# A change to a kernel

A Trainium2 kernel in Tile for eight cores. Each change is traced through the code before it is run; then its result is given, and at the end why.

## The inputs

From the reference program:

~~~python
kernel_name = 'mk_conv_attn_hybrid_d2_conv_nchw768_r4_b6fe8a'
~~~

The reference program's inputs, by name, type and shape, before any split over the cores:

~~~text
x: bfloat16 [4, 192, 16, 16]
L0_conv_w1: bfloat16 [2, 8, 24, 24]
L0_conv_b1: bfloat16 [2, 8, 24]
L0_conv_w2: bfloat16 [2, 8, 24, 24]
L0_conv_b2: bfloat16 [2, 8, 24]
L1_attn_w_qkv: bfloat16 [192, 576]
L1_attn_b_qkv: bfloat16 [576]
L1_attn_w_proj: bfloat16 [192, 192]
L1_attn_b_proj: bfloat16 [192]
L1_ffn_w_gate: bfloat16 [192, 16]
L1_ffn_expert_bias: bfloat16 [16]
L1_ffn_wg: bfloat16 [16, 192, 384]
L1_ffn_wu: bfloat16 [16, 192, 384]
L1_ffn_wd: bfloat16 [16, 384, 192]
L1_ffn_swg: bfloat16 [192, 384]
L1_ffn_swu: bfloat16 [192, 384]
L1_ffn_swd: bfloat16 [384, 192]
~~~

## The kernel

This version passes the check below.

~~~python
import ml_dtypes
import numpy as np
import concourse.bass as bass
from concourse import mybir
F32 = mybir.dt.float32
BF = mybir.dt.bfloat16
FP = mybir.dt.float16
ALU = mybir.AluOpType
ACT = mybir.ActivationFunctionType
AX = mybir.AxisListType
LAM = 0.01
MODES = ((0, 64), (64, 128), (112, 144))
def input_shard_spec():
    return {"x": (("core_a", "core_b"), None, None, None)}
def _dft():
    j = np.arange(16)
    mh, mw = np.repeat(j, 16), np.tile(j, 16)
    kh, kw = np.repeat(j, 9), np.tile(np.arange(9), 16)
    ph = 2 * np.pi * ((np.outer(kh, mh) + np.outer(kw, mw)) % 16) / 16
    wt = np.where((kw == 0) | (kw == 8), 1.0, 2.0)[:, None]
    fr, fi = np.cos(ph) / 16, -np.sin(ph) / 16
    gr, gi = wt * np.cos(ph) / 16, -wt * np.sin(ph) / 16
    ft = np.concatenate([fr, fi], 0).T.reshape(128, 2, 288)
    g = np.stack([gr, gi], 0).reshape(2, 144, 64, 4).transpose(0, 1, 3, 2)
    gt = np.zeros((128, 3, 4, 64))
    for k, (m0, m1) in enumerate(MODES):
        n = m1 - m0
        for r in range(2):
            gt[r * n : r * n + n, k] = g[r, m0:m1]
            if k == 2:
                gt[r * n : r * n + MODES[1][1] - m0, k] = 0.0
    return ft.reshape(128, 576).astype(np.float16), gt.reshape(128, 768).astype(np.float16)
def _consts():
    c = np.zeros((128, 340), np.float32)
    c[:, 0:128] = np.eye(128)
    for b in range(4):
        c[24 * b : 24 * b + 24, 128 + 24 * b : 152 + 24 * b] = 1.0
    c[:, 224:320] = -c[:, 128:224]
    c[:, 320:336] = np.arange(16)
    c[:, 336:340] = np.repeat(np.eye(4), 32, axis=0)
    return c.astype(ml_dtypes.bfloat16)
SEL = 1024
def _dispatch_consts():
    return (np.triu(np.ones((128, 128)), 1) - SEL * np.eye(128)).astype(np.float16)
SEGS = (
    (0, 0, 0, 0, 128, 0),
    (1, 2, 3, 64, 192, 0),
    (0, 1, 1, 64, 192, 0),
    (1, 1, 2, 0, 128, 0),
    (1, 0, 0, 128, 192, 0),
    (1, 0, 1, 0, 64, 64),
    (0, 2, 2, 128, 192, 0),
    (0, 2, 3, 0, 64, 64),
)
def kernel(tc, ins, outs):
    nc = tc.nc
    PE, V, A, G, S = nc.tensor, nc.vector, nc.scalar, nc.gpsimd, nc.sync
    ET = mybir.EngineType
    out = outs[0]
    ft_np, g_np = _dft()
    ft_d = nc.inline_tensor(ft_np, name="ft_const")
    g_d = nc.inline_tensor(g_np, name="g_const")
    c_d = nc.inline_tensor(_consts(), name="b_const")
    e_d = nc.inline_tensor(_dispatch_consts(), name="d_const")
    with tc.sbuf_pool(name="main", bufs=1) as sb, tc.sbuf_pool(name="wk", bufs=2) as wk, tc.psum_pool(name="ps", bufs=6) as ps, tc.psum_pool(name="pf", bufs=1) as pf:
        def bank(shape, dt, name):
            return ps.tile(shape, dt, name=name, tag="bank")
        bankA = pf.tile([128, 512], F32, name="bankA")
        bankB = pf.tile([128, 512], F32, name="bankB")
        xr = sb.tile([128, 2, 192], BF, name="xr")
        ft = sb.tile([128, 2, 288], FP, name="ft")
        cst = sb.tile([128, 340], BF, name="cst")
        w1p = sb.tile([96, 4, 24], BF, name="w1p")
        w2p = sb.tile([96, 4, 24], BF, name="w2p")
        w1bd = sb.tile([97, 3, 2, 96], BF, name="w1bd")
        w2bd = sb.tile([97, 3, 2, 96], BF, name="w2bd")
        gc = sb.tile([128, 3, 4, 64], FP, name="gc")
        wqkv = sb.tile([97, 2, 576], BF, name="wqkv")
        wpA = sb.tile([128, 192], BF, name="wpA")
        wpB = sb.tile([65, 192], BF, name="wpB")
        wgt = sb.tile([64, 3, 16], BF, name="wgt")
        ebr = sb.tile([128, 16], BF, name="ebr")
        row = lambda ap: ap.rearrange("(u f) -> u f", u=1)
        S.dma_start(out=ft[:], in_=ft_d[:, :].rearrange("p (q k) -> p q k", q=2))
        A.dma_start(out=xr[:], in_=ins["x"].rearrange("b c h w -> (b c h w)").rearrange("(p q c) -> p q c", p=128, q=2))
        with nc.allow_non_contiguous_dma("small"):
            S.dma_start(out=w1p[:], in_=ins["L0_conv_w1"].rearrange("r (h n) i o -> (n i) (r h) o", h=2))
            S.dma_start(out=cst[:], in_=c_d[:, :])
            S.dma_start(out=w2p[:], in_=ins["L0_conv_w2"].rearrange("r (h n) i o -> (n i) (r h) o", h=2))
        S.dma_start(out=w1bd[96:97, 1:3, :, :].rearrange("u r h p -> u (r h p)"), in_=row(ins["L0_conv_b1"].rearrange("r n o -> (r n o)")))
        S.dma_start(out=w2bd[96:97, 1:3, :, :].rearrange("u r h p -> u (r h p)"), in_=row(ins["L0_conv_b2"].rearrange("r n o -> (r n o)")))
        cum = sb.tile([128, 128], FP, name="cum")
        wsgu = sb.tile([128, 1152], BF, name="wsgu")
        wsd = sb.tile([128, 3, 192], BF, name="wsd")
        wgu = sb.tile([128, 16, 3, 384], BF, name="wgu")
        wda = sb.tile([128, 16, 576], BF, name="wda")
        ogu = sb.tile([128, 8, 3, 384], BF, name="ogu")
        oda = sb.tile([128, 8, 576], BF, name="oda")
        def load_gu(k, u):
            src = ins["L1_ffn_" + ("wg", "wu")[u]][4 * k : 4 * k + 4]
            S.dma_start(out=wgu[64 * u : 64 * u + 64, 4 * k : 4 * k + 4].rearrange("p e q f -> p e (q f)"), in_=src.rearrange("e (p q) f -> p e (q f)", q=3))
        def load_d(k):
            S.dma_start(out=wda[:, 4 * k : 4 * k + 4, :], in_=ins["L1_ffn_wd"][4 * k : 4 * k + 4].rearrange("e (p q) f -> p e (q f)", p=128))
        load_gu(0, 0)
        S.dma_start(out=gc[:], in_=g_d[:, :].rearrange("p (k i g) -> p k i g", k=3, i=4))
        S.dma_start(out=wqkv[0:96], in_=ins["L1_attn_w_qkv"].rearrange("(p q) f -> p q f", q=2))
        S.dma_start(out=wqkv[96:97, 0, :], in_=row(ins["L1_attn_b_qkv"]))
        load_gu(0, 1)
        S.dma_start(out=wpA[:], in_=ins["L1_attn_w_proj"][0:128, :])
        S.dma_start(out=wpB[0:64], in_=ins["L1_attn_w_proj"][128:192, :])
        S.dma_start(out=wpB[64:65, :], in_=row(ins["L1_attn_b_proj"]))
        load_d(0)
        S.dma_start(out=wgt[:], in_=ins["L1_ffn_w_gate"].rearrange("(p q) f -> p q f", q=3))
        S.dma_start(out=ebr[:], in_=row(ins["L1_ffn_expert_bias"]).to_broadcast([128, 16]))
        load_gu(1, 0)
        S.dma_start(out=cum[:], in_=e_d[:, :])
        S.dma_start(out=wsgu[0:64], in_=ins["L1_ffn_swg"].rearrange("(p q) f -> p (q f)", p=64))
        S.dma_start(out=wsgu[64:128], in_=ins["L1_ffn_swu"].rearrange("(p q) f -> p (q f)", p=64))
        S.dma_start(out=wsd[:], in_=ins["L1_ffn_swd"].rearrange("(p q) f -> p q f", p=128))
        load_gu(1, 1)
        for k in (2, 3):
            load_gu(k, 0)
            load_gu(k, 1)
        for k in (1, 2, 3):
            load_d(k)
        ident, iota = cst[:, 0:128], cst[:, 320:336]
        mine = [sb.tile([96, 128], BF, name=f"mine{q}") for q in range(2)]
        with tc.manual_schedule(engines={ET.PE, ET.Activation, ET.DVE, ET.Pool}):
            wz = sb.tile([128, 256], FP, name="wz")
            V.memset(wz[:], 0.0)
            scratch = [bankB]
            def spin(cols):
                while cols > 0:
                    n = min(256, cols)
                    PE.matmul(scratch[0][:, 0:n], wz[:, 0:128], wz[:, 0:n], start=True, stop=True)
                    cols -= n
            nlam = sb.tile([128, 1], F32, name="nlam")
            eps5 = sb.tile([128, 1], F32, name="eps5")
            dmy = sb.tile([1, 8], F32, name="dmy")
            V.memset(eps5[:], 1e-5)
            V.memset(nlam[:], -LAM)
            A.activation(dmy[0:1, 0:1], eps5[0:1, :], ACT.Sqrt)
            vhalf = V.snap(V.partition_id() % 2)
            xs = [sb.tile([97, 288], FP, name=f"xs{h}") for h in range(2)]
            o1s = [sb.tile([97, 288], FP, name=f"o1s{h}") for h in range(2)]
            for h in range(2):
                G.memset(xs[h][96:97, :], 1.0)
            for h in range(2):
                G.memset(o1s[h][96:97, 0:144], 1.0)
            o2s = [sb.tile([128, 192], FP, name=f"o2s{k}") for k in range(3)]
            hT = sb.tile([97, 2, 256], FP, name="hT")
            oTA = sb.tile([128, 128], FP, name="oTA")
            oTB = sb.tile([65, 128], FP, name="oTB")
            G.memset(hT[96:97, 0, :], 1.0)
            G.memset(oTB[64:65, :], 1.0)
            vs = sb.tile([128, 2, 12, 17], FP, name="vs")
            G.memset(vs[:, :, :, 16:17], 1.0)
            identh = sb.tile([128, 128], FP, name="identh")
            blk = lambda ap: ap.rearrange("p (b o) -> p b o", b=4)
            msk, nmsk = blk(cst[0:96, 128:224]), blk(cst[0:96, 224:320])
            bcw = lambda w, r, h: w[:, 2 * r + h, :].unsqueeze(1).to_broadcast([96, 4, 24])
            for h in range(2):
                for r in range(2):
                    V.tensor_tensor(out=blk(w1bd[0:96, 2 * r, h, :]), in0=bcw(w1p, r, h), in1=msk, op=ALU.mult)
                G.tensor_tensor(out=blk(w1bd[0:96, 1, h, :]), in0=bcw(w1p, 1, h), in1=nmsk, op=ALU.mult)
            for h in range(2):
                for r in range(2):
                    G.tensor_tensor(out=blk(w2bd[0:96, 1 + r, h, :]), in0=bcw(w2p, r, h), in1=msk, op=ALU.mult)
                G.tensor_tensor(out=blk(w2bd[0:96, 0, h, :]), in0=bcw(w2p, 1, h), in1=nmsk, op=ALU.mult)
            nidt = sb.tile([128, 128], BF, name="nidt")
            nident = nidt[:, :]
            wqk = sb.tile([97, 2, 832], BF, name="wqk")
            for q in range(2):
                kk = 97 - q
                G.memset(wqk[0:kk, q, :], 0.0)
                G.tensor_copy(wqk[0:kk, q, 0:768].rearrange("p (h d) -> p h d", d=32)[:, :, 0:16], wqkv[0:kk, q, 0:384].rearrange("p (h d) -> p h d", d=16))
            G.tensor_scalar_mul(nident, ident, -1.0)
            qk = sb.tile([128, 4, 384], FP, name="qk")
            spin(3072)
            xps = [bank([96, 288], F32, f"xps{h}") for h in range(2)]
            for h in range(2):
                for q in range(2):
                    PE.matmul(xps[h][:], xr[:, q, 96 * h : 96 * h + 96], ft[:, q, :], start=(q == 0), stop=(q == 1))
            A.copy(xs[0][0:96, :], xps[0][:])
            V.tensor_copy(xs[1][0:96, :], xps[1][:])
            V.tensor_copy(identh[:], ident)
            o1ps = [bank([96, 288], F32, f"o1ps{h}") for h in range(2)]
            for h in range(2):
                PE.matmul(o1ps[h][:, 0:144], w1bd[0:97, 1, h, :], xs[h][0:97, 144:288], start=True, stop=False, skip_group_check=True)
                PE.matmul(o1ps[h][:, 144:288], w1bd[0:97, 2, h, :], xs[h][0:97, 0:144], start=False, stop=False, skip_group_check=True)
                PE.matmul(o1ps[h][:], w1bd[0:96, 0, h, :], xs[h][0:96, :], start=False, stop=True, skip_group_check=True)
            A.activation(o1s[0][0:96, :], o1ps[0][:], ACT.Relu)
            V.tensor_scalar_max(o1s[1][0:96, :], o1ps[1][:], 0.0)
            tps = bankA[:, 0:384].rearrange("p (s c) -> p s c", s=2)
            tdst = lambda s: tps[s[5] : s[5] + s[4] - s[3], s[0], :].rearrange("p (g j) -> p j g", j=3)[:, s[1], :]
            for n, sg in enumerate(SEGS):
                PE.matmul(tdst(sg), xr[:, sg[2] % 2, sg[3] : sg[4]], ident.rearrange("p (g a) -> p a g", a=2)[:, sg[2] // 2, :], start=(n == 0), stop=False, skip_group_check=True)
            o2ps = [bank([2 * (m1 - m0), 192], F32, f"o2ps{k}") for k, (m0, m1) in enumerate(MODES)]
            for k, (m0, m1) in enumerate(MODES):
                n = m1 - m0
                for h in range(2):
                    for c in range(2):
                        for r in range(2):
                            kk = 97 - c
                            PE.matmul(
                                o2ps[k][n * r : n * r + n, 96 * h : 96 * h + 96], o1s[h][0:kk, 144 * c + m0 : 144 * c + m1], w2bd[0:kk, 1 + r - c, h, :],
                                start=(h == 0 and c == 0), stop=(h == 1 and c == 1), skip_group_check=True, tile_position=(0, n * r),
                            )
            tb = wk.tile([128, 192], FP, name="ssb")
            tcc = wk.tile([128, 192], FP, name="ssc")
            ta = [wk.tile([128, 192], F32, name=f"ssa{k}") for k in range(2)]
            V.tensor_scalar_min(ta[0][:], o2ps[0][:], -LAM)
            V.scalar_tensor_tensor(out=o2s[0][:], in0=o2ps[0][:], scalar=LAM, in1=ta[0][:], op0=ALU.max, op1=ALU.add)
            A.activation(tb[:], o2ps[1][:], ACT.Relu, bias=nlam[:])
            A.activation(tcc[:], o2ps[1][:], ACT.Relu, bias=nlam[:], scale=-1.0)
            V.tensor_scalar_min(ta[1][0:64, :], o2ps[2][:], -LAM)
            V.tensor_sub(o2s[1][:], tb[:], tcc[:])
            V.scalar_tensor_tensor(out=o2s[2][0:64, :], in0=o2ps[2][:], scalar=LAM, in1=ta[1][0:64, :], op0=ALU.max, op1=ALU.add)
            spin(768)
            for k, (m0, m1) in enumerate(MODES):
                for n, sg in enumerate(SEGS):
                    kk = 2 * (m1 - m0)
                    PE.matmul(tdst(sg), o2s[k][0:kk, sg[3] : sg[4]], gc[0:kk, k, sg[2], :], start=False, stop=(k == 2 and n == 7), skip_group_check=True)
            st = wk.tile([128, 2, 6], F32, name="st")
            mv = wk.tile([128, 2, 2], F32, name="mv")
            hn = sb.tile([128, 2, 192], FP, name="hn")
            src = [tps[:, bass.ds(vhalf, 1), :], tps[:, bass.ds(1 - vhalf, 1), :]]
            for s in range(2):
                V.bn_stats(out=st[:, s, :], in_=src[s].rearrange("p a c -> p (a c)"))
            rs = wk.tile([128, 2, 1], F32, name="rs1")
            for s in range(2):
                V.bn_aggr(out=mv[:, s, :], in_=st[:, s, :])
                A.activation(rs[:, s, :], mv[:, s, 1:2], ACT.Sqrt, bias=eps5[:])
            A.activation(dmy[0:1, 1:2], eps5[0:1, :], ACT.Exp)
            for i in range(2):
                V.reciprocal(rs[:, i, :], rs[:, i, :])
            for i in range(2):
                V.tensor_scalar(out=hn[:, i : i + 1, :], in0=src[i], scalar1=mv[:, i, 0:1], scalar2=rs[:, i, 0:1], op0=ALU.subtract, op1=ALU.mult)
            thi = sb.tile([128, 192], FP, name="thi")
            tlo = sb.tile([128, 192], FP, name="tlo")
            spin(3072)
            hTp = [bank([96, 256], FP, f"hTp{q}") for q in range(2)]
            for i in range(2):
                for q in range(2):
                    PE.transpose(hTp[q][:, 128 * i : 128 * i + 128], hn[:, i, :].rearrange("p (c q) -> p q c", q=2)[:, q, :], identh[:])
            V.tensor_copy(hT[0:96, 0, :], hTp[0][:])
            A.copy(hT[0:96, 1, :], hTp[1][:])
            spin(512)
            scratch[0] = bankB[:, 256:512]
            h0 = (0, 4, 8, 10)
            win = lambda chunk, kk, col: wqk[0:kk, chunk, 2 * col : 2 * col + 128]
            for t in range(4):
                xp = bank([128, 384], F32, f"qk{t}")
                for c0, c1, col in ((0, 128, 0), (128, 384, 192)):
                    rhs = hT[:, :, 0 : c1 - c0]
                    PE.matmul(xp[:, c0:c1], win(0, 97, col + 16 * h0[t]), rhs[0:97, 0, :], start=(c0 == 0), stop=False, skip_group_check=True)
                    PE.matmul(xp[:, c0:c1], win(1, 96, col + 16 * h0[t]), rhs[0:96, 1, :], start=False, stop=(c0 > 0), skip_group_check=True)
                if t == 1:
                    A.copy(qk[:, t, :], xp[:])
                else:
                    V.tensor_copy(qk[:, t, :], xp[:])
            qs, ks = qk[:, :, 0:128], qk[:, :, 128:384]
            units = [(i, 0, 1, i, 4 + i) for i in range(4)] + [(i, 2, 3, 8 + i, 10 + i) for i in range(2)]
            mx = sb.tile([128, 12], BF, name="mx")
            stp, pt = {}, {}
            def score_t(us):
                for u in us:
                    stp[u] = bank([128, 2, 2, 128], F32, f"stp{u}")
                    pt[u] = wk.tile([128, 2, 2, 128], BF, name="pt", bufs=6)
                for a in range(2):
                    for kc in range(2):
                        for u in us:
                            score_block(stp[u][:], u, a, kc, start=(a == 0 and kc == 0))
                for u in us:
                    A.activation(pt[u][:], stp[u][:], ACT.Exp, scale=0.25)
            def score_block(dst, u, a, kc, start):
                t, p0 = units[u][1 + a], 32 * units[u][0]
                PE.matmul(
                    dst[:, a, kc, :], ks[p0 : p0 + 16, t, 128 * kc : 128 * kc + 128], qs[p0 : p0 + 16, t, :],
                    start=start, stop=(a == 1 and kc == 1), skip_group_check=True, tile_position=(p0, 0),
                )
            def shifted(u):
                rows, cols = bankA[:, :].rearrange("p (a k) -> p a k", a=2), bankA[:, :].rearrange("p (a k t) -> p a k t", a=2, k=2)
                for a in range(2):
                    i, t, p0 = units[u][0], units[u][1 + a], 32 * units[u][0]
                    PE.matmul(rows[:, a, :], qs[p0 : p0 + 16, t, :], ks[p0 : p0 + 16, t, :], start=True, stop=True, tile_position=(p0, 0))
                V.tensor_reduce(out=mx[:, 2 * u : 2 * u + 2], in_=rows, axis=AX.X, op=ALU.max)
                for a in range(2):
                    PE.matmul(
                        cols[:, a, :, :], mx[:, 2 * u + a : 2 * u + a + 1].to_broadcast([128, 128]), nident.unsqueeze(1).to_broadcast([128, 2, 128]),
                        start=(a == 0), stop=False, skip_group_check=True,
                    )
                for a in range(2):
                    for kc in range(2):
                        score_block(cols, u, a, kc, start=False)
                A.activation(pt[u][:], cols, ACT.Exp, scale=0.25)
            def weighted(us):
                for u in us:
                    for a in range(2):
                        h = units[u][3 + a]
                        for kc in range(2):
                            PE.matmul(ops[h // 8][:, h % 8, :], pt[u][:, a, kc, :], vs[:, kc, h, :], start=(kc == 0), stop=(kc == 1))
            sq = sb.tile([128, 4, 384], BF, name="sq")
            nm = wk.tile([128, 1], BF, name="nm")
            nmx = wk.tile([1, 1], F32, name="nmx")
            safe = wk.tile([1, 1], mybir.dt.int32, name="safe")
            for t in range(2):
                G.tensor_tensor(out=sq[:, t, :], in0=qk[:, t, :], in1=qk[:, t, :], op=ALU.mult)
            V.tensor_tensor(out=sq[:, 2:4, :], in0=qk[:, 2:4, :], in1=qk[:, 2:4, :], op=ALU.mult)
            iom, ioo = sb.tile([128, 32], FP, name="iom"), sb.tile([128, 256], FP, name="ioo")
            jobs, ones = sb.tile([128, 8, 16], FP, name="jobs"), sb.tile([128, 16], FP, name="ones")
            G.iota(iom[:], [[1, 32]], base=-SEL, channel_multiplier=0, allow_small_or_imprecise_dtypes=True)
            G.iota(ioo[:], [[1, 256]], base=32 - SEL, channel_multiplier=0, allow_small_or_imprecise_dtypes=True)
            G.iota(jobs[:], [[1, 8], [0, 16]], base=0, channel_multiplier=0, allow_small_or_imprecise_dtypes=True)
            G.memset(ones[:], 1.0)
            score_t((0, 1, 2, 3))
            vps = bank([128, 2, 192], F32, "vps")
            for s in range(2):
                PE.matmul(vps[:, s, :], hT[0:97, 0, 128 * s : 128 * s + 128], wqkv[0:97, 0, 384:576], start=True, stop=False)
                PE.matmul(vps[:, s, :], hT[0:96, 1, 128 * s : 128 * s + 128], wqkv[0:96, 1, 384:576], start=False, stop=True)
            V.tensor_copy(vs[:, :, :, 0:16], vps[:].rearrange("p s (h d) -> p s h d", h=12))
            spin(512)
            score_t((4, 5))
            ops = [bankB[:, 0:136].rearrange("p (h d) -> p h d", h=8), None]
            npb = bank([128, 512], F32, "nps")
            nps = npb[:, 0:48].rearrange("p (n h) -> p n h", n=12)
            for n in range(12):
                PE.matmul(nps[:, n, :], sq[:, n // 3, 128 * (n % 3) : 128 * (n % 3) + 128], cst[:, 336:340], start=(n == 0), stop=(n == 11), skip_group_check=True)
            V.tensor_reduce(out=nm[:], in_=npb[:, 0:48], axis=AX.X, op=ALU.max)
            V.tensor_copy(thi[:].unsqueeze(1), src[0])
            spin(512)
            weighted((0,))
            nmT = bank([1, 128], BF, "nmT")
            PE.transpose(nmT[:], nm[:], ident)
            V.tensor_reduce(out=nmx[:], in_=nmT[:], axis=AX.X, op=ALU.max)
            V.tensor_scalar(out=safe[:], in0=nmx[:], scalar1=300.0, scalar2=None, op0=ALU.is_le)
            on = sb.tile([128, 12, 16], FP, name="on")
            onf = on[:].rearrange("p h d -> p (h d)")
            rec = wk.tile([128, 12, 1], F32, name="rec")
            ops[1] = bank([128, 4, 17], F32, "opsB")
            oTp = [bank([128, 128], FP, "oTpA"), bank([64, 128], FP, "oTpB")]
            pps = bank([128, 192], F32, "pps")
            def reciprocals(part):
                V.reciprocal(rec[:, 8 * part : 8 * part + 8 - 4 * part], ops[part][:, :, 16:17])
            def normalize(part):
                h0_, n = 8 * part, 8 - 4 * part
                V.tensor_tensor(out=on[:, h0_ : h0_ + n, :], in0=ops[part][:, :, 0:16], in1=rec[:, h0_ : h0_ + n].to_broadcast([128, n, 16]), op=ALU.mult)
            def residual():
                PE.matmul(pps[:], identh[:], thi[:], start=True, stop=False)
                PE.matmul(pps[:], identh[:], tlo[:], start=False, stop=False)
            weighted((1,))
            spin(256)
            weighted((2,))
            scratch[0] = npb[:, 256:512]
            weighted((3,))
            reciprocals(0)
            normalize(0)
            V.tensor_sub(tlo[:].unsqueeze(1), src[0], thi[:].unsqueeze(1))
            spin(512)
            small = nc.values_load(safe[0:1, 0:1], min_val=0, max_val=1, skip_runtime_bounds_check_because="the result of a comparison")
            weighted((4,))
            weighted((5,))
            spin(192)
            PE.transpose(oTp[0][:], onf[:, 0:128], identh[:])
            reciprocals(1)
            V.tensor_copy(oTA[:], oTp[0][:])
            normalize(1)
            residual()
            spin(256)
            PE.transpose(oTp[1][:], onf[:, 128:192], identh[:])
            PE.matmul(pps[:], oTA[:], wpA[:], start=False, stop=False)
            V.tensor_copy(oTB[0:64, :], oTp[1][:])
            spin(512)
            PE.matmul(pps[:], oTB[:], wpB[:], start=False, stop=True)
            with tc.If(small < 1, preferred_fallthrough_block=False):
                for u in range(6):
                    shifted(u)
                weighted(range(6))
                for part in range(2):
                    reciprocals(part)
                    normalize(part)
                PE.transpose(oTp[0][:], onf[:, 0:128], identh[:])
                PE.transpose(oTp[1][:], onf[:, 128:192], identh[:])
                V.tensor_copy(oTA[:], oTp[0][:])
                V.tensor_copy(oTB[0:64, :], oTp[1][:])
                residual()
                PE.matmul(pps[:], oTA[:], wpA[:], start=False, stop=False)
                PE.matmul(pps[:], oTB[:], wpB[:], start=False, stop=True)
            scratch[0] = bankA
            A.activation(dmy[0:1, 2:3], eps5[0:1, :], ACT.Sqrt)
            ts = sb.tile([128, 192], FP, name="ts")
            h2 = sb.tile([128, 192], FP, name="h2")
            h2x = sb.tile([128, 3, 2, 64], FP, name="h2x")
            h2c = lambda q: h2x[:, q].rearrange("p d c -> p (d c)")
            st2 = wk.tile([128, 6], F32, name="st2")
            mv2 = wk.tile([128, 1, 2], F32, name="mv2")
            V.bn_stats(out=st2[:], in_=pps[:])
            V.bn_aggr(out=mv2[:, 0, :], in_=st2[:])
            xc = sb.tile([128, 192], FP, name="xc")
            rs2 = wk.tile([128, 1], F32, name="rs2")
            V.tensor_scalar(out=xc[:], in0=pps[:], scalar1=mv2[:, 0, 0:1], scalar2=None, op0=ALU.subtract)
            A.activation(rs2[:], mv2[:, 0, 1:2], ACT.Sqrt, bias=eps5[:])
            A.activation(dmy[0:1, 3:4], eps5[0:1, :], ACT.Silu)
            V.reciprocal(rs2[:], rs2[:])
            thirds = lambda t: t.rearrange("p (c q) -> p q c", q=3)
            V.tensor_scalar(out=h2[:], in0=xc[:], scalar1=rs2[:], scalar2=None, op0=ALU.mult)
            G.tensor_copy(h2x[:], thirds(h2[:]).unsqueeze(2).to_broadcast([128, 3, 2, 64]))
            spin(1280)
            xcT = sb.tile([64, 3, 128], FP, name="xcT")
            xcTp = bank([64, 3, 128], FP, "xcTp")
            for q in range(3):
                PE.transpose(xcTp[:, q, :], thirds(xc[:])[:, q, :], identh[:])
            spin(256)
            V.tensor_copy(xcT[:], xcTp[:])
            h2T = sb.tile([128, 3, 128], FP, name="h2T")
            h2Tp = bank([128, 3, 128], FP, "h2Tp")
            for q in range(3):
                for d in range(2):
                    PE.transpose(h2Tp[64 * d : 64 * d + 64, q, :], thirds(h2[:])[:, q, :], identh[:], tile_position=(0, 64 * d))
            A.copy(ts[:], pps[:])
            yT = [bankB[0:96, 0:128], bankA[0:96, 0:128]]
            comb = sb.tile([128, 16], FP, name="comb")
            m8 = wk.tile([128, 8], F32, name="m8")
            i8 = wk.tile([128, 8], mybir.dt.uint32, name="i8")
            dl = wk.tile([128, 1], F32, name="dl")
            th = wk.tile([128, 1], F32, name="th")
            w2 = wk.tile([128, 2], F32, name="w2")
            oh = wk.tile([128, 2, 16], FP, name="oh")
            lpt = bank([128, 512], F32, "lps")
            lps = lpt[:, 0:16]
            V.tensor_copy(h2T[:], h2Tp[:])
            spin(256)
            for q in range(3):
                PE.matmul(lps, xcT[:, q, :], wgt[:, q, :], start=(q == 0), stop=(q == 2), skip_group_check=True)
            lg = wk.tile([128, 16], F32, name="lg")
            V.scalar_tensor_tensor(out=lg[:], in0=lps, scalar=rs2[:], in1=ebr[:], op0=ALU.mult, op1=ALU.add)
            V.max(out=m8[:], in_=lg[:])
            V.max_index(out=i8[:], in_max=m8[:], in_values=lg[:])
            V.tensor_tensor(out=oh[:], in0=iota.unsqueeze(1).to_broadcast([128, 2, 16]), in1=i8[:, 0:2].unsqueeze(2).to_broadcast([128, 2, 16]), op=ALU.is_equal)
            V.tensor_sub(dl[:], m8[:, 0:1], m8[:, 1:2])
            spin(512)
            sg_, pn = bank([128, 3, 128], F32, "gs"), bank([128, 2, 16], F32, "pn")
            hgp = {g: bank([128, 3, 128], F32, f"hgp{g}") for g in range(2)}
            su_ = bank([128, 3, 128], F32, "us")
            for m in range(3):
                for q in range(3):
                    for r, dst in ((0, sg_), (1, su_)):
                        wv = wsgu[:, :].rearrange("p (q c i) -> p q i c", q=3, i=3)
                        PE.matmul(dst[:, m, :], wv[64 * r : 64 * r + 64, q, m, :], h2T[64 * r : 64 * r + 64, q, :], start=(q == 0), stop=(q == 2), tile_position=(64 * r, 0))
            ssg = wk.tile([128, 3, 128], BF, name="ssg")
            sat = wk.tile([128, 3, 128], BF, name="sat")
            A.activation(th[:], dl[:], ACT.Tanh, scale=0.5)
            A.activation(ssg[:], sg_[:], ACT.Silu)
            for j in range(2):
                PE.matmul(pn[:, 0, :], cum[:], oh[:, j, :], start=(j == 0), stop=False, skip_group_check=True)
            for j in range(2):
                PE.matmul(pn[:, 1, :], ones[:, 0:1].to_broadcast([128, 128]), oh[:, j, :], start=False, stop=(j == 1), skip_group_check=True)
            disp = sb.tile([128, 24, 32], FP, name="disp")
            hgs = sb.tile([128, 6, 3, 128], FP, name="hgs")
            dispf = disp[:].rearrange("p e s -> p (e s)")
            def slots(g, pos, n=1):
                V.tensor_tensor(
                    out=disp[:, 4 * g : 4 * g + 4 * n, :], in0=pos[:, 0, 4 * g : 4 * g + 4 * n].unsqueeze(2).to_broadcast([128, 4 * n, 32]),
                    in1=iom[:].unsqueeze(1).to_broadcast([128, 4 * n, 32]), op=ALU.is_equal,
                )
            def copy(engine, dst, src):
                (A.copy if engine is A else V.tensor_copy)(dst, src)
            def gather(g, engine=A):
                if g not in hgp:
                    hgp[g] = bank([128, 3, 128], F32, f"hgp{g}")
                for q in range(3):
                    PE.matmul(hgp[g][:, q, :], h2c(q), dispf[:, 128 * g : 128 * g + 128], start=(q == 0), stop=(q == 2), skip_group_check=True)
                if g == 0:
                    A.copy(hgs[:, 0, 0], hgp[0][:, 0])
                    A.copy(hgs[:, 0, 1:3], hgp[0][:, 1:3])
                else:
                    copy(engine, hgs[:, g], hgp[g][:])
            x1, x2, x3, xb, xd, xo, xt = [wk.tile([128, 16], F32, name=f"x{i}") for i in range(7)]
            pnc = wk.tile([128, 2, 16], F32, name="pnc")
            eb = wk.tile([1, 8, 16], F32, name="eb")
            ef = wk.tile([1, 8], F32, name="ef")
            nb = wk.tile([1, 1], mybir.dt.int32, name="nb")
            ei = wk.tile([1, 8], mybir.dt.int32, name="ei")
            cmb0 = wk.tile([128, 16], F32, name="cmb0")
            xp2 = wk.tile([128, 2, 16], F32, name="xp2")
            os2 = wk.tile([128, 2, 1], F32, name="os2")
            slots(0, pn)
            V.tensor_copy(pnc[:], pn[:])
            V.tensor_scalar(out=x1[:], in0=pn[:, 1, :], scalar1=32.5, scalar2=None, op0=ALU.is_gt)
            slots(1, pnc)
            V.scalar_tensor_tensor(out=x2[:], in0=pnc[:, 1, :], scalar=64.5, in1=x1[:], op0=ALU.is_gt, op1=ALU.add)
            slots(2, pnc, 2)
            V.scalar_tensor_tensor(out=x3[:], in0=pnc[:, 1, :], scalar=96.5, in1=x2[:], op0=ALU.is_gt, op1=ALU.add)
            V.tensor_scalar(out=xt[:], in0=pnc[:, 0, :], scalar1=32.0 - SEL, scalar2=-2048.0, op0=ALU.is_lt, op1=ALU.mult)
            V.tensor_tensor_scan(out=xb[:], data0=ones[:], data1=x3[:], initial=0.0, op0=ALU.mult, op1=ALU.add)
            V.tensor_tensor(out=eb[:], in0=xb[0:1, :].unsqueeze(1).to_broadcast([1, 8, 16]), in1=jobs[0:1], op=ALU.is_le)
            V.tensor_sub(xd[:], xb[:], x3[:])
            V.tensor_copy(nb[:], xb[0:1, 15:16])
            V.tensor_reduce(out=ef[:], in_=eb[:], axis=AX.X, op=ALU.add)
            V.scalar_tensor_tensor(out=xo[:], in0=xd[:], scalar=32.0, in1=pnc[:, 0, :], op0=ALU.mult, op1=ALU.add)
            V.tensor_scalar_min(ei[:], ef[:], 15.0)
            V.tensor_add(xo[:], xo[:], xt[:])
            V.tensor_tensor(out=xp2[:], in0=oh[:], in1=xo[:].unsqueeze(1).to_broadcast([128, 2, 16]), op=ALU.mult)
            V.tensor_reduce(out=os2[:].rearrange("p a b -> p (a b)"), in_=xp2[:], axis=AX.X, op=ALU.add)
            dw = sb.tile([128, 24, 32], FP, name="dw")
            dwf = dw[:].rearrange("p e s -> p (e s)")
            od = wk.tile([128, 256], FP, name="od")
            ow = [wk.tile([128, 256], FP, name=f"ow{k}") for k in range(2)]
            G.tensor_scalar(out=w2[:, 0:1], in0=th[:], scalar1=0.5, scalar2=0.5, op0=ALU.mult, op1=ALU.add)
            G.tensor_scalar(out=w2[:, 1:2], in0=th[:], scalar1=-0.5, scalar2=0.5, op0=ALU.mult, op1=ALU.add)
            cmb1 = wk.tile([128, 16], F32, name="cmb1")
            for k, dst in enumerate((cmb0, cmb1)):
                G.tensor_scalar(out=dst[:], in0=oh[:, k, :], scalar1=w2[:, k : k + 1], scalar2=None, op0=ALU.mult)
            G.tensor_tensor(out=comb[:], in0=cmb0[:], in1=cmb1[:], op=ALU.add)
            def over_disp(n):
                V.tensor_scalar(out=od[:, 128 * n : 128 * n + 128], in0=ioo[:, 128 * n : 128 * n + 128], scalar1=os2[:, 0, :], scalar2=None, op0=ALU.is_equal)
                V.scalar_tensor_tensor(
                    out=dispf[:, 512 + 128 * n : 640 + 128 * n], in0=ioo[:, 128 * n : 128 * n + 128], scalar=os2[:, 1, :],
                    in1=od[:, 128 * n : 128 * n + 128], op0=ALU.is_equal, op1=ALU.add,
                )
            at, aT, yg, sgs = {}, {}, {}, {}
            pwT = sb.tile([128, 6, 128], FP, name="pwT")
            def gu(g, j):
                return wgu[:, 4 * g + j] if g < 4 else ogu[:, 4 * g + j - 16]
            def wdn(g, j):
                return wda[:, 4 * g + j] if g < 4 else oda[:, 4 * g + j - 16]
            def block_expert(j, engine):
                return nc.values_load(ei[0:1, j : j + 1], engines=(engine,), min_val=0, max_val=15, skip_runtime_bounds_check_because="a count of true comparisons, cut at 15")
            def fetch_gu(j, e):
                V.tensor_copy(ogu[:, j].rearrange("p q f -> p (q f)"), wgu[:, bass.ds(e, 1)].rearrange("p a q f -> p (a q f)"))
            def fetch_d(j, e):
                V.tensor_copy(oda[:, j], wda[:, bass.ds(e, 1)].rearrange("p a f -> p (a f)"))
            def fetch_dma(jobs):
                es = [block_expert(j, ET.SP) for j in jobs]
                for j, e in zip(jobs, es):
                    S.dma_start(out=ogu[:, j].rearrange("p q f -> p (q f)"), in_=wgu[:, bass.ds(e, 1)].rearrange("p a q f -> p (a q f)"))
                for j, e in zip(jobs, es):
                    S.dma_start(out=oda[:, j], in_=wda[:, bass.ds(e, 1)].rearrange("p a f -> p (a f)"))
            def gate_up(g):
                dst = [bankA[:, 0:384] if g in (2, 4) else bank([128, 384], F32, f"ge{g}")[:], bankB[:, 0:384] if g == 2 else bank([128, 384], F32, f"ue{g}")[:]]
                for q in range(3):
                    for j in range(4):
                        for u in range(2):
                            p = slice(64 * u, 64 * u + 64)
                            PE.matmul(
                                dst[u][32 * j : 32 * j + 32, :], hgs[p, g, q, 32 * j : 32 * j + 32], gu(g, j)[p, q, :],
                                start=(q == 0), stop=(q == 2), skip_group_check=True, tile_position=(64 * u, 32 * j),
                            )
                sgs[g] = wk.tile([128, 384], BF, name="sg", bufs=3)
                A.activation(sgs[g][:], dst[0], ACT.Silu)
                return dst[1]
            def times(g, ue):
                at[g] = wk.tile([128, 384], BF, name="at", bufs=3)
                V.tensor_tensor(out=at[g][:], in0=ue, in1=sgs[g][:], op=ALU.mult)
            def turn(g, engine=A):
                tp = bank([128, 3, 128], BF, f"tp{g}")
                for m in range(3):
                    PE.transpose(tp[:, m, :], at[g][:, m:384:3], ident)
                aT[g] = wk.tile([128, 3, 128], BF, name="aT", bufs=3)
                copy(engine, aT[g][:], tp[:])
            def down(g):
                yp = bank([128, 192], F32, f"yp{g}")
                for m in range(3):
                    for j in range(4):
                        PE.matmul(
                            yp[32 * j : 32 * j + 32, :], aT[g][:, m, 32 * j : 32 * j + 32], wdn(g, j)[:, 192 * m : 192 * m + 192],
                            start=(m == 0), stop=(m == 2), skip_group_check=True, tile_position=(0, 32 * j),
                        )
                yg[g] = wk.tile([128, 192], FP, name="yg", bufs=6)
                A.copy(yg[g][:], yp[:])
            def scatter(g, last=False):
                for q in range(2):
                    PE.matmul(yT[q], yg[g][:, 96 * q : 96 * q + 96], pwT[:, g, :], start=False, stop=last, skip_group_check=True)
            def turn_dw(gs):
                tp = bank([128, len(gs), 128], FP, "dwp")
                for i, g in enumerate(gs):
                    PE.transpose(tp[:, i, :], dwf[:, 128 * g : 128 * g + 128], identh[:])
                A.copy(pwT[:, gs[0] : gs[-1] + 1, :], tp[:])
            spin(256)
            gather(0)
            gather(1)
            sus = wk.tile([128, 3, 128], F32, name="sus")
            A.copy(sus[:], su_[:])
            u0 = gate_up(0)
            gather(2)
            gather(3)
            G.tensor_tensor(out=dw[:, 0:16, :], in0=disp[:, 0:16, :], in1=comb[:].unsqueeze(2).to_broadcast([128, 16, 32]), op=ALU.mult)
            for n in range(2):
                b = slice(128 * n, 128 * n + 128)
                for k in range(2):
                    G.tensor_scalar(out=ow[k][:, b], in0=ioo[:, b], scalar1=os2[:, k, :], scalar2=w2[:, k : k + 1], op0=ALU.is_equal, op1=ALU.mult)
                G.tensor_tensor(out=dwf[:, 512 + 128 * n : 640 + 128 * n], in0=ow[0][:, b], in1=ow[1][:, b], op=ALU.add)
                if n == 0:
                    G.tensor_tensor(out=sat[:], in0=sus[:], in1=ssg[:], op=ALU.mult)
            def over_disp(n):
                b = slice(128 * n, 128 * n + 128)
                V.tensor_scalar(out=od[:, b], in0=ioo[:, b], scalar1=os2[:, 0, :], scalar2=None, op0=ALU.is_equal)
                V.scalar_tensor_tensor(out=dispf[:, 512 + 128 * n : 640 + 128 * n], in0=ioo[:, b], scalar=os2[:, 1, :], in1=od[:, b], op0=ALU.is_equal, op1=ALU.add)
            e = {}
            def expert_reg(j):
                e[j] = block_expert(j, ET.DVE)
            u1 = gate_up(1)
            times(0, u0)
            expert_reg(0)
            over_disp(0)
            fetch_gu(0, e[0])
            expert_reg(1)
            u2 = gate_up(2)
            times(1, u1)
            turn(0)
            u3 = gate_up(3)
            fetch_gu(1, e[1])
            expert_reg(2)
            gather(4)
            turn(1)
            down(0)
            fetch_gu(2, e[2])
            expert_reg(3)
            fetch_gu(3, e[3])
            times(2, u2)
            times(3, u3)
            turn_dw((0, 1, 2, 3))
            u4 = gate_up(4)
            down(1)
            turn(2)
            fetch_d(0, e[0])
            times(4, u4)
            turn(3)
            for j in range(1, 4):
                fetch_d(j, e[j])
            for q in range(2):
                PE.matmul(yT[q], ts[:, 96 * q : 96 * q + 96], identh[:], start=True, stop=False, skip_group_check=True)
            for m in range(3):
                for q in range(2):
                    PE.matmul(yT[q], wsd[:, m, 96 * q : 96 * q + 96], sat[:, m, :], start=False, stop=False, skip_group_check=True)
            turn(4, V)
            turn_dw((4,))
            down(2)
            down(3)
            scatter(0)
            scatter(1)
            blocks = nc.values_load(nb[0:1, 0:1], min_val=0, max_val=8, skip_runtime_bounds_check_because="a sum of true comparisons over 256 routed tokens")
            scatter(2)
            down(4)
            with tc.If(blocks > 4, preferred_fallthrough_block=False):
                fetch_dma((4, 5, 6, 7))
                over_disp(1)
                gather(5)
                times(5, gate_up(5))
                turn_dw((5,))
                turn(5)
                down(5)
                scatter(5)
            scatter(3)
            scatter(4, last=True)
            V.tensor_copy(mine[0][:], yT[0])
            A.copy(mine[1][:], yT[1])
        every = [sb.tile([96, 8, 128], BF, name=f"every{q}") for q in range(2)]
        ov = out.rearrange("b (q p) h w -> q p b (h w)", q=2)
        pieces = ((0, 0, 96), (1, 0, 96))
        with tc.collective(replica_groups=[list(range(8))], shared_outs=[e[:] for e in every], sems=2) as cc:
            for i, (q, p0, p1) in enumerate(pieces):
                cc.remote_dma_broadcast_einops(every[q][p0:p1], mine[q][p0:p1], remote_sem=cc.sems[i], repeat="R p f -> S p R f")
            for i, (q, p0, p1) in enumerate(pieces):
                cc.wait_inc(cc.sems[i], 16, acquire=[every[q][p0:p1]])
        for i, (q, p0, p1) in enumerate(pieces):
            (S, A)[i % 2].dma_start(out=ov[q][p0:p1], in_=every[q][p0:p1].rearrange("p (b f) n -> p b (f n)", f=2))
~~~

## The check

Each version is built for the chip and then run in the instruction-level simulator with its race detector on. The run must end, and the outputs must be finite and agree with the reference within bounds. A version can fail by a data race, a semaphore race, a deadlock, NaN or inf, wrong values, a read of memory that it has not written, or a refusal by the build. The simulator fills memory that was never written with NaN and refuses most reads of bytes that still belong to an earlier tile. Tile gives a tile its slot at its first write; tiles of one tag take their slots in the order in which the code first writes them, while other ready work may be reordered; a deadlock over slots is found when the kernel is built.

## Change 1, to the kernel above

~~~diff
--- before.py
+++ after.py
@@ -175,7 +175,7 @@
                 G.memset(wqk[0:kk, q, :], 0.0)
                 G.tensor_copy(wqk[0:kk, q, 0:768].rearrange("p (h d) -> p h d", d=32)[:, :, 0:16], wqkv[0:kk, q, 0:384].rearrange("p (h d) -> p h d", d=16))
             G.tensor_scalar_mul(nident, ident, -1.0)
-            qk = sb.tile([128, 4, 384], FP, name="qk")
+            qk = sb.tile([128, 3, 384], FP, name="qk")
             spin(3072)
             xps = [bank([96, 288], F32, f"xps{h}") for h in range(2)]
             for h in range(2):
@@ -247,20 +247,18 @@
             A.copy(hT[0:96, 1, :], hTp[1][:])
             spin(512)
             scratch[0] = bankB[:, 256:512]
-            h0 = (0, 4, 8, 10)
             win = lambda chunk, kk, col: wqk[0:kk, chunk, 2 * col : 2 * col + 128]
-            for t in range(4):
-                xp = bank([128, 384], F32, f"qk{t}")
-                for c0, c1, col in ((0, 128, 0), (128, 384, 192)):
-                    rhs = hT[:, :, 0 : c1 - c0]
-                    PE.matmul(xp[:, c0:c1], win(0, 97, col + 16 * h0[t]), rhs[0:97, 0, :], start=(c0 == 0), stop=False, skip_group_check=True)
-                    PE.matmul(xp[:, c0:c1], win(1, 96, col + 16 * h0[t]), rhs[0:96, 1, :], start=False, stop=(c0 > 0), skip_group_check=True)
-                if t == 1:
-                    A.copy(qk[:, t, :], xp[:])
-                else:
-                    V.tensor_copy(qk[:, t, :], xp[:])
+            for t in range(3):
+                for c0, n, col, engine in ((128, 256, 192, V if t == 2 else A), (0, 128, 0, A if t == 2 else V)):
+                    xp = bank([128, n], F32, f"qk{t}{c0}")
+                    PE.matmul(xp[:], win(0, 97, col + 64 * t), hT[0:97, 0, 0:n], start=True, stop=False)
+                    PE.matmul(xp[:], win(1, 96, col + 64 * t), hT[0:96, 1, 0:n], start=False, stop=True)
+                    if engine is A:
+                        A.copy(qk[:, t, c0 : c0 + n], xp[:])
+                    else:
+                        V.tensor_copy(qk[:, t, c0 : c0 + n], xp[:])
             qs, ks = qk[:, :, 0:128], qk[:, :, 128:384]
-            units = [(i, 0, 1, i, 4 + i) for i in range(4)] + [(i, 2, 3, 8 + i, 10 + i) for i in range(2)]
+            units = [((i, 0, 32 * i), (4 + i, 1, 32 * i)) for i in range(4)] + [((8 + i, 2, 32 * i), (10 + i, 2, 32 * i + 64)) for i in range(2)]
             mx = sb.tile([128, 12], BF, name="mx")
             stp, pt = {}, {}
             def score_t(us):
@@ -268,13 +266,15 @@
                     stp[u] = bank([128, 2, 2, 128], F32, f"stp{u}")
                     pt[u] = wk.tile([128, 2, 2, 128], BF, name="pt", bufs=6)
                 for a in range(2):
+                    if a and 4 in us:
+                        spin(128)
                     for kc in range(2):
                         for u in us:
                             score_block(stp[u][:], u, a, kc, start=(a == 0 and kc == 0))
                 for u in us:
                     A.activation(pt[u][:], stp[u][:], ACT.Exp, scale=0.25)
             def score_block(dst, u, a, kc, start):
-                t, p0 = units[u][1 + a], 32 * units[u][0]
+                _, t, p0 = units[u][a]
                 PE.matmul(
                     dst[:, a, kc, :], ks[p0 : p0 + 16, t, 128 * kc : 128 * kc + 128], qs[p0 : p0 + 16, t, :],
                     start=start, stop=(a == 1 and kc == 1), skip_group_check=True, tile_position=(p0, 0),
@@ -282,7 +282,8 @@
             def shifted(u):
                 rows, cols = bankA[:, :].rearrange("p (a k) -> p a k", a=2), bankA[:, :].rearrange("p (a k t) -> p a k t", a=2, k=2)
                 for a in range(2):
-                    i, t, p0 = units[u][0], units[u][1 + a], 32 * units[u][0]
+                    _, t, p0 = units[u][a]
+                    spin(128)
                     PE.matmul(rows[:, a, :], qs[p0 : p0 + 16, t, :], ks[p0 : p0 + 16, t, :], start=True, stop=True, tile_position=(p0, 0))
                 V.tensor_reduce(out=mx[:, 2 * u : 2 * u + 2], in_=rows, axis=AX.X, op=ALU.max)
                 for a in range(2):
@@ -291,22 +292,22 @@
                         start=(a == 0), stop=False, skip_group_check=True,
                     )
                 for a in range(2):
+                    spin(128)
                     for kc in range(2):
                         score_block(cols, u, a, kc, start=False)
                 A.activation(pt[u][:], cols, ACT.Exp, scale=0.25)
             def weighted(us):
                 for u in us:
                     for a in range(2):
-                        h = units[u][3 + a]
+                        h = units[u][a][0]
                         for kc in range(2):
                             PE.matmul(ops[h // 8][:, h % 8, :], pt[u][:, a, kc, :], vs[:, kc, h, :], start=(kc == 0), stop=(kc == 1))
-            sq = sb.tile([128, 4, 384], BF, name="sq")
+            sq = sb.tile([128, 3, 384], BF, name="sq")
             nm = wk.tile([128, 1], BF, name="nm")
             nmx = wk.tile([1, 1], F32, name="nmx")
             safe = wk.tile([1, 1], mybir.dt.int32, name="safe")
-            for t in range(2):
-                G.tensor_tensor(out=sq[:, t, :], in0=qk[:, t, :], in1=qk[:, t, :], op=ALU.mult)
-            V.tensor_tensor(out=sq[:, 2:4, :], in0=qk[:, 2:4, :], in1=qk[:, 2:4, :], op=ALU.mult)
+            G.tensor_tensor(out=sq[:, 0, :], in0=qk[:, 0, :], in1=qk[:, 0, :], op=ALU.mult)
+            V.tensor_tensor(out=sq[:, 1:3, :], in0=qk[:, 1:3, :], in1=qk[:, 1:3, :], op=ALU.mult)
             iom, ioo = sb.tile([128, 32], FP, name="iom"), sb.tile([128, 256], FP, name="ioo")
             jobs, ones = sb.tile([128, 8, 16], FP, name="jobs"), sb.tile([128, 16], FP, name="ones")
             G.iota(iom[:], [[1, 32]], base=-SEL, channel_multiplier=0, allow_small_or_imprecise_dtypes=True)
@@ -323,10 +324,10 @@
             score_t((4, 5))
             ops = [bankB[:, 0:136].rearrange("p (h d) -> p h d", h=8), None]
             npb = bank([128, 512], F32, "nps")
-            nps = npb[:, 0:48].rearrange("p (n h) -> p n h", n=12)
-            for n in range(12):
-                PE.matmul(nps[:, n, :], sq[:, n // 3, 128 * (n % 3) : 128 * (n % 3) + 128], cst[:, 336:340], start=(n == 0), stop=(n == 11), skip_group_check=True)
-            V.tensor_reduce(out=nm[:], in_=npb[:, 0:48], axis=AX.X, op=ALU.max)
+            nps = npb[:, 0:36].rearrange("p (n h) -> p n h", n=9)
+            for n in range(9):
+                PE.matmul(nps[:, n, :], sq[:, n // 3, 128 * (n % 3) : 128 * (n % 3) + 128], cst[:, 336:340], start=(n == 0), stop=(n == 8), skip_group_check=True)
+            V.tensor_reduce(out=nm[:], in_=npb[:, 0:36], axis=AX.X, op=ALU.max)
             V.tensor_copy(thi[:].unsqueeze(1), src[0])
             spin(512)
             weighted((0,))
@@ -633,14 +634,13 @@
             for m in range(3):
                 for q in range(2):
                     PE.matmul(yT[q], wsd[:, m, 96 * q : 96 * q + 96], sat[:, m, :], start=False, stop=False, skip_group_check=True)
+            blocks = nc.values_load(nb[0:1, 0:1], min_val=0, max_val=8, skip_runtime_bounds_check_because="a sum of true comparisons over 256 routed tokens")
             turn(4, V)
             turn_dw((4,))
+            scatter(0)
+            scatter(1)
             down(2)
             down(3)
-            scatter(0)
-            scatter(1)
-            blocks = nc.values_load(nb[0:1, 0:1], min_val=0, max_val=8, skip_runtime_bounds_check_because="a sum of true comparisons over 256 routed tokens")
-            scatter(2)
             down(4)
             with tc.If(blocks > 4, preferred_fallthrough_block=False):
                 fetch_dma((4, 5, 6, 7))
@@ -651,6 +651,7 @@
                 turn(5)
                 down(5)
                 scatter(5)
+            scatter(2)
             scatter(3)
             scatter(4, last=True)
             V.tensor_copy(mine[0][:], yT[0])
~~~

### Trace

1. Hunks in order.
 - `qk` shrinks from `[128, 4, 384]` to `[128, 3, 384]`.
 - The projection loop now has three trips of two `bank` tiles each (`[128, 256]` for K, `[128, 128]` for Q), copied by A or V. `units` now holds triples (head, t, first partition).
 - `score_t` gains `spin(128)` between `a` values when unit 4 is present. `score_block` takes `t, p0` per `a`.
 - `shifted` takes `t, p0` per `a` and gains four `spin(128)` calls.
 - `weighted` takes its head from the triple. `sq` shrinks to three tiles; G squares t=0 and V squares t=1..2.
 - The norm matmuls drop from 12 to 9, and the reduce covers 36 columns.
 - `blocks` is loaded earlier, `scatter(0)`/`scatter(1)` move ahead of `down(2)`, and `scatter(2)` moves after the `If`.

2. Windows. `win` takes `wqk` columns `2*col : 2*col + 128`.
 - For Q, `col + 64*t` gives 0:128, 128:256 and 256:384. For K (col 192) it gives 384:512, 512:640 and 640:768.
 - Each head takes 32 columns of `wqk`, of which the first 16 are data. Tile t therefore holds heads 4t..4t+3 at partitions 0, 32, 64, 96.
 - All of 0:768 is memset and then partly overwritten, so the zero pads are defined. The old fourth window reached the tail 768:832, which is now simply unread.

3. Units.
 - Unit 0 is (0,0,0),(4,1,0). Unit 3 is (3,0,96),(7,1,96). Unit 4 is (8,2,0),(10,2,64). Unit 5 is (9,2,32),(11,2,96).
 - Head 10 is 4·2+2, at partition 64. Head 11 is at 96. All agree with step 2.
 - `weighted` with unit 5 writes `ops[1]` at 9%8=1 and 11%8=3, inside its 4 heads, and reads `vs` heads 9 and 11. Units 0 to 3 cover heads 0..7 in `ops[0]`. Every head appears once.

4. Projection shapes and slots.
 - K: `xp[:]` is `[128, 256]` F32, 1 KiB, with `hT[0:97, 0, 0:256]` and then `hT[0:96, 1, 0:256]` as moving operands. Start and stop bracket one group in its own bank. Q uses tokens 0:128, the core's own, as before.
 - The destination `qk[:, t, 128:384]` or `qk[:, t, 0:128]` is filled for every t. Names `qk0128`, `qk00`, ... are distinct.
 - Is there a slot cycle? The tag has six slots. The two `hTp` tiles hold two until their copies into `hT`, which these matmuls need anyway, so the six `xp` tiles fit. `stp0` then waits for a `qk` copy already queued on A or V, and that copy waits only on earlier PE work. No cycle.

5. Row tiles sharing a bank. The Trainium skill's PSUM page warns that different row tiles may not access one bank at the same time, and that software must keep them apart.
 - Formerly both `a` of a unit used one `p0`. Now `stp[4]` gets rows at 0 (a=0) and 64 (a=1), and `stp[5]` gets 32 and 96. Can they run together?
 - Trips for `score_t((4, 5))`: a=0 issues row 0, row 32, row 0, row 32. Then `spin(128)` runs `PE.matmul(scratch[0][:, 0:n], wz[:, 0:128], ...)` on all 128 rows. Then a=1 issues rows 64, 96, 64, 96.
 - The skill's TensorE page states that matmuls start and end in program order, with overlap coming from disjoint row groups. The spin shares rows with both sides: it cannot stream through row 0 before the a=0 stream, and row 64 cannot stream before the spin. The two row tiles therefore do not run side by side in the bank.
 - `score_t((0, 1, 2, 3))` needs no spin: bank `stp[u]` sees only row 32u.

6. The spin's target there.
 - `scratch[0]` is `bankB[:, 256:512]`, so columns 256:384 of bankB. `ops[0]` in `bankB[:, 0:136]` is first written later, by `weighted((0,))`, so no open group loses its bits.
 - The `stp` group itself lies in another bank. Its start came at a=0, kc=0; the later blocks find bits clear and overwrite. The values hold.

7. `shifted`.
 - Inside the `If`, `scratch[0]` is `npb[:, 256:512]`. Each `rows` matmul and each `a` of the `cols` blocks has a full-array spin in front. Unit 4: spin, row 0, spin, row 64; V reduces; the two full mx matmuls; spin, row 0 twice, spin, row 64 twice. Row tiles in bankA never adjoin.
 - The spin's `start=True` clears npb's bank, not bankA, so the `cols` accumulation over `nident` keeps its bits.
 - Is `npb` still live? Its life now reaches past the `If`. Tiles of the tag held up to there are `nps`, `opsB`, `oTpA`, `oTpB` and `pps`, plus a finished `nmT`: six. The next tile, `xcTp`, is first written after the `If`. No deadlock.
 - The norms in `npb[:, 0:36]` were reduced before `scratch[0]` became that bank, so overwriting other columns hurts nothing.

8. Norms.
 - n=0..8 reads `sq[:, n // 3, ...]`: n=0 gives t=0 block 0, n=4 gives t=1 block 1, n=8 gives t=2 block 2. All are written by G (t=0) or V (`sq[:, 1:3, :]`).
 - Columns 4n..4n+3 fill 0:36, exactly what the reduce reads, so no unwritten column is read. Group start is at n=0 and stop at n=8. G touches only SBUF.

9. Does the earlier `blocks` read an unwritten `nb`? `V.tensor_copy(nb[:], xb[0:1, 15:16])` comes long before. On DVE the last use of `e[3]` is `fetch_d(3, e[3])`, ahead of the load in both orders, so the new position overlaps no block-expert register.

10. Scatters.
 - `scatter(0)` needs `yg[0]`, `yg[1]` follows for `scatter(1)`; `down(0)` and `down(1)` precede both. `pwT[:, 0:4]` comes from `turn_dw((0, 1, 2, 3))`, also earlier. The `ts` matmuls with `start=True` precede them, so the bits are set and they add.
 - Could `yg[2]` be lost by waiting past the `If`? `yg` has `bufs=6` and only six tiles, `yg[5]` included, so no slot is reused.
 - `gate_up(5)` uses `bank` tiles, not bankA/bankB, so yT survives. Addition order changes only F32 rounding. `last=True` is still on `scatter(4)`.
 - `aT` has three slots. `turn(4, V)` takes `aT[1]`'s after `down(1)`, unchanged.

11. Weighing. Heads, windows and norms agree, slots close without a cycle, and the moved scatters have their data. The riskiest new access is the a=1 write from row tile 64 into `stp[4]`, already written from row tile 0. The line `if a and 4 in us: spin(128)` closes it, with its counterparts in `shifted`. The residual risk is how strictly the conflict is modelled. The forecast is a pass.

Verdict before the run: it passes the check (chance of passing: 87 in 100).

### Result

The version failed with a data race.

~~~text
concourse.bass_interp.WorkerRaceCondition: Worker process crashed during simulation: 1 (exit code 1), 2 (exit code 1), 3 (exit code 1), 4 (exit code 1), 5 (exit code 1), 6 (exit code 1), 7 (exit code 1), 8 (exit code 1)
Worker 1 raised bass_rust.PsumBankConflict: PSUM bank conflict (core 0): PE WRITE(stp4_430) and the earlier PE WRITE(stp4_430) both use PSUM bank 5, partitions 0-31, and nothing orders them: the earlier instruction is PE instruction #272 and engine PE is only synchronized with PE instructions through #248. PSUM collision: two Tensor Engine matmuls from different row tiles (stationary operands at SBUF partitions 0 and 64, tiling mode 32x128) write the same PSUM bank quadrant (partitions 0-127 and 0-127) without ordering. The PE array runs different row tiles of one tiling mode concurrently; on  [cut]
Prior Instruction I-436 :  PE Matmult out=[dt.float32@stp4_430_set+128:[[512, 128], [1, 128]]] in=[dt.float16@qk_211_set+768:[[1152, 16], [1, 128]], dt.float16@qk_211_set+1024:[[1152, 16], [1, 128]]] start_tensor_calc=False stop_tensor_calc=False tile_size=(32, 128) tile_position=(0, 0) ldweights=False  layer=timed_kernel
Current Instruction I-439 :  PE Matmult out=[dt.float32@stp4_430_set+256:[[512, 128], [1, 128]]] in=[dt.float16@qk_211_set+74496:[[1152, 16], [1, 128]], dt.float16@qk_211_set+74624:[[1152, 16], [1, 128]]] start_tensor_calc=False stop_tensor_calc=False tile_size=(32, 128) tile_position=(64, 0) ldweights=False  layer=timed_kernel
Prior Instruction Traceback:
File "kernel.py", line 324, in kernel
score_t((4, 5))
File "kernel.py", line 273, in score_t
score_block(stp[u][:], u, a, kc, start=(a == 0 and kc == 0))
File "kernel.py", line 278, in score_block
PE.matmul(
Fil
~~~

## Trying a fix

Step 5 found this hazard but trusted a queue-order spin. In `stp4_430` (bank 5), #272 writes from row 0 and I-439 from row 64; PE is synchronized only through #248, so `spin(128)` supplies no synchronization. The message is cut after "concurrently; on". Separate banks cure it, in `shifted` too.

~~~diff
--- before.py
+++ after.py
@@ -263,38 +263,43 @@
             stp, pt = {}, {}
             def score_t(us):
+                apart = 4 in us
                 for u in us:
-                    stp[u] = bank([128, 2, 2, 128], F32, f"stp{u}")
+                    if apart:
+                        stp[u] = [bank([128, 1, 2, 128], F32, f"stp{u}{a}") for a in range(2)]
+                    else:
+                        stp[u] = [bank([128, 2, 2, 128], F32, f"stp{u}")]
                     pt[u] = wk.tile([128, 2, 2, 128], BF, name="pt", bufs=6)
                 for a in range(2):
-                    if a and 4 in us:
-                        spin(128)
                     for kc in range(2):
                         for u in us:
-                            score_block(stp[u][:], u, a, kc, start=(a == 0 and kc == 0))
+                            dst = stp[u][a][:, 0, kc, :] if apart else stp[u][0][:, a, kc, :]
+                            score_block(dst, u, a, kc, start=(kc == 0 and (apart or a == 0)), stop=(kc == 1 and (apart or a == 1)))
                 for u in us:
-                    A.activation(pt[u][:], stp[u][:], ACT.Exp, scale=0.25)
-            def score_block(dst, u, a, kc, start):
+                    for a, sc in enumerate(stp[u]):
+                        A.activation(pt[u][:, a : a + 1] if apart else pt[u][:], sc[:], ACT.Exp, scale=0.25)
+            def score_block(dst, u, a, kc, start, stop):
                 _, t, p0 = units[u][a]
                 PE.matmul(
-                    dst[:, a, kc, :], ks[p0 : p0 + 16, t, 128 * kc : 128 * kc + 128], qs[p0 : p0 + 16, t, :],
-                    start=start, stop=(a == 1 and kc == 1), skip_group_check=True, tile_position=(p0, 0),
+                    dst, ks[p0 : p0 + 16, t, 128 * kc : 128 * kc + 128], qs[p0 : p0 + 16, t, :],
+                    start=start, stop=stop, skip_group_check=True, tile_position=(p0, 0),
                 )
             def shifted(u):
-                rows, cols = bankA[:, :].rearrange("p (a k) -> p a k", a=2), bankA[:, :].rearrange("p (a k t) -> p a k t", a=2, k=2)
+                rows = [bankA[:, 0:256], bankB[:, 0:256]]
+                cols = [r.rearrange("p (k t) -> p k t", k=2) for r in rows]
                 for a in range(2):
                     _, t, p0 = units[u][a]
-                    spin(128)
-                    PE.matmul(rows[:, a, :], qs[p0 : p0 + 16, t, :], ks[p0 : p0 + 16, t, :], start=True, stop=True, tile_position=(p0, 0))
-                V.tensor_reduce(out=mx[:, 2 * u : 2 * u + 2], in_=rows, axis=AX.X, op=ALU.max)
+                    PE.matmul(rows[a], qs[p0 : p0 + 16, t, :], ks[p0 : p0 + 16, t, :], start=True, stop=True, tile_position=(p0, 0))
+                for a in range(2):
+                    V.tensor_reduce(out=mx[:, 2 * u + a : 2 * u + a + 1], in_=rows[a], axis=AX.X, op=ALU.max)
                 for a in range(2):
                     PE.matmul(
-                        cols[:, a, :, :], mx[:, 2 * u + a : 2 * u + a + 1].to_broadcast([128, 128]), nident.unsqueeze(1).to_broadcast([128, 2, 128]),
-                        start=(a == 0), stop=False, skip_group_check=True,
+                        cols[a], mx[:, 2 * u + a : 2 * u + a + 1].to_broadcast([128, 128]), nident.unsqueeze(1).to_broadcast([128, 2, 128]),
+                        start=True, stop=False, skip_group_check=True,
                     )
                 for a in range(2):
-                    spin(128)
                     for kc in range(2):
-                        score_block(cols, u, a, kc, start=False)
-                A.activation(pt[u][:], cols, ACT.Exp, scale=0.25)
+                        score_block(cols[a][:, kc, :], u, a, kc, start=False, stop=(kc == 1))
+                for a in range(2):
+                    A.activation(pt[u][:, a, :, :], cols[a], ACT.Exp, scale=0.25)
             def weighted(us):
                 for u in us:
~~~

Each bank now sees one row tile until another engine has read it, so the next row tile waits on that reader. `score_t((4, 5))` takes four of the six slots, all released by its own activations; `nps` comes after. In `shifted`, `bankB` is free: `normalize(0)` has read `ops[0]`, and `weighted` refills it. New risks are the two added slot turns and a fault the race hid; both look small. Chance of passing: 88 in 100.

The patched version passed the check.

The run confirms that separate banks close the race in `score_t`; the patched version was not run on a chip. The patch cures the fault and keeps the three-tile packing. It gives up one shared bank and one `Exp` per unit for units 4 and 5. `shifted` is split for all six units, and no run tested that hunk alone. "Each bank now sees one row tile" is false there: the full-array `mx` matmuls write the same banks.

## Why change 1 failed

The rule that decides the case is the PSUM page's, in the Trainium skill: different row tiles may not access one PSUM bank at the same time, and software must synchronize them. Here Tile adds nothing between the two TensorE writes to `stp[4]` beyond queue order.

Before the change, `t, p0 = units[u][1 + a], 32 * units[u][0]` gave both heads of a unit one row tile, so queue order was enough.

On a chip, unordered row tiles of one tiling mode that write the same PSUM bank quadrant raise error 1004 at four or more columns. Whether an intervening full-array matmul keeps them apart was not tried on one, so harm here is unclear.

The trace in hindsight. Step 5 went wrong. It found the right bank and rows, then closed with "The two row tiles therefore do not run side by side in the bank." It took matmul start and end order, plus rows shared with the spin, for ordering of the PSUM writes. The TensorE page shows tiles overlapping while starts and ends stay in program order, and `spin` writes another bank with no wait on another engine. The demand for software synchronization, which the step itself quotes, was enough to leave the question open.

Step 7's "Row tiles in bankA never adjoin" rests on the same premise: for units 4 and 5, `rows` and `cols` got their row tiles with only spins and other queued matmuls between some of them. The failing run's message does not reach these lines; the patched version gives each head of a unit its own bank there. Step 11 repeats the error by naming the spin line as what closes the risk.

To carry over. When a change makes two row tiles of one tiling mode write the same PSUM bank quadrant, look for a wait or an explicit drain between the writes or keep the row tiles in separate banks. A full-array matmul between them did not count as order for this checker.
